# A change to a kernel

A Trainium2 kernel in raw Bass for eight cores. Each change is traced through the code before it is run; then its result is given, and at the end why.

## The inputs

From the reference program:

~~~python
kernel_name = 'mk_seq_postln_d1_jaxref_1024_58aef8'
def setup_inputs(seed: int = 0):
    np.random.seed(seed)
    _w = jnp.asarray
    def _L0_attn_setup():
        import jax, jax.numpy as jnp
        import numpy as np
        B, S, D, H = (2, 2048, 1024, 16)
        HD = D // H
        def _rope_cos_sin(seq_len, head_dim, base=10000.0):
            i = jnp.arange(head_dim // 2, dtype=jnp.float32)
            theta = base ** (-2.0 * i / head_dim)
            m = jnp.arange(seq_len, dtype=jnp.float32)
            ang = jnp.outer(m, theta)
            return (jnp.cos(ang), jnp.sin(ang))
        def _apply_rope(x, cos, sin):
            xr = x[..., 0::2]
            xi = x[..., 1::2]
            c = cos[None, :, None, :]
            s = sin[None, :, None, :]
            out_r = xr * c - xi * s
            out_i = xr * s + xi * c
            return jnp.stack([out_r, out_i], axis=-1).reshape(x.shape)
        key = jax.random.key(seed)
        ks = jax.random.split(key, 7)
        sc = 1.0 / np.sqrt(D)
        return {'x': jax.random.normal(ks[0], (B, S, D), dtype=jnp.float32), 'wq_w': jax.random.normal(ks[1], (D, D), dtype=jnp.float32) * sc, 'wq_b': jax.random.normal(ks[2], (D,), dtype=jnp.float32) * 0.01, 'wk_w': jax.random.normal(ks[3], (D, D), dtype=jnp.float32) * sc, 'wk_b': jax.random.normal(ks[4], (D,), dtype=jnp.float32) * 0.01, 'wv_w': jax.random.normal(ks[5], (D, D), dtype=jnp.float32) * sc, 'wv_b': jax.random.normal(ks[6], (D,), dtype=jnp.float32) * 0.01}
    _L0_attn_in = _L0_attn_setup()
    def _L0_ffn_setup():
        import jax, jax.numpy as jnp
        import numpy as np
        FP8_MAX = 448.0
        SCALE = 1.0
        _FP8_DTYPE = getattr(jnp, 'float8_e4m3fn', jnp.float16)
        def quantize_e4m3(t, scale):
            return jnp.clip(t / scale, -FP8_MAX, FP8_MAX).astype(_FP8_DTYPE)
        key = jax.random.key(seed)
        kx, kw = jax.random.split(key)
        B, N, C, F = (8, 4096, 1024, 1024)
        x = jax.random.normal(kx, (B, N, C), dtype=jnp.float32)
        weight = jax.random.normal(kw, (F, C), dtype=jnp.float32) * 0.02
        bias = jnp.zeros((F,), dtype=jnp.float32)
        return {'x': x, 'weight': weight, 'bias': bias}
    _L0_ffn_in = _L0_ffn_setup()
    _d = {
        "L0_attn_x": _L0_attn_in["x"],
        "L0_attn_wq_w": _L0_attn_in["wq_w"],
        "L0_attn_wq_b": _L0_attn_in["wq_b"],
        "L0_attn_wk_w": _L0_attn_in["wk_w"],
        "L0_attn_wk_b": _L0_attn_in["wk_b"],
        "L0_attn_wv_w": _L0_attn_in["wv_w"],
        "L0_attn_wv_b": _L0_attn_in["wv_b"],
        "L0_ffn_weight": _L0_ffn_in["weight"],
        "L0_ffn_bias": _L0_ffn_in["bias"],
    }
    _x0 = _d["L0_attn_x"]
    _d["L0_attn_x"] = jax.random.normal(jax.random.fold_in(jax.random.key(seed), 1), (8, 2048, 1024), dtype=_x0.dtype)
    del _x0
    return _d
~~~

## The kernel

This version passes the check below. Parts that the changes do not touch are left out, as marked.

~~~python
import numpy as np
import ml_dtypes
import concourse.bass as bass
import concourse.mybir as mybir
from concourse.bass_utils import run_bass_kernel_spmd
from contextlib import ExitStack
F32 = mybir.dt.float32
BF16 = mybir.dt.bfloat16
F8 = mybir.dt.float8e4
AF = mybir.ActivationFunctionType
ALU = mybir.AluOpType
B, S, D, H, HD = 8, 2048, 1024, 16, 64
NT = S // 128
NC = D // 128
NP = H // 2
SHIFT = -8.0
EPS = 1e-5
SWAP = [k ^ 1 for k in range(32)]
NB = 32
NSTEP = NB * NT
SPLIT = 28
def block_of(b):
    if b < 16:
        return b // 8, (b % 8) // 2, b % 2
    if b < SPLIT:
        return 2 + b % 4 // 2, (b - 16) // 4, b % 2
    return 2 + b % 2, 3, (b - SPLIT) // 2
def q_block(p, c):
    return 8 * (p // 2) + 2 * c + p % 2 if p < 4 else 16 + 4 * c + p - 4
JOBS = []
JIDX = {}
FILL = {}
JEND = {}
MMS = {"K": 8, "Q": 8, "V": 16, "T": 4, "F": 8}
def place(job, n0, n1):
    j = len(JOBS)
    JOBS.append(job)
    JIDX[job] = j
    total = MMS[job[0]]
    lo = 0
    for n in range(n0, n1):
        hi = total * (n - n0 + 1) // (n1 - n0)
        if hi > lo:
            FILL.setdefault(n, []).append((j, lo, hi))
            lo = hi
    JEND[j] = n1 - 1
def place_run(jobs, n0, n1):
    ticks = 8 * len(jobs)
    t = 0
    for n in range(n0, n1):
        end = ticks * (n - n0 + 1) // (n1 - n0)
        while t < end:
            job, lo = jobs[t // 8], t % 8
            hi = min(8, lo + end - t)
            w = MMS[job[0]] // 8
            if lo == 0:
                JIDX[job] = len(JOBS)
                JOBS.append(job)
            j = JIDX[job]
            FILL.setdefault(n, []).append((j, lo * w, hi * w))
            t += hi - lo
            if hi == 8:
                JEND[j] = n
for _lo in range(0, 8, 2):
    for _job in (("K", 0, 0), ("Q", 0, 0)):
        if _lo == 0:
            JIDX[_job] = len(JOBS)
            JOBS.append(_job)
            JEND[JIDX[_job]] = -1
        FILL.setdefault(-1, []).append((JIDX[_job], _lo, _lo + 2))
for _n, _jobs in ((0, [("V", 0, 0), ("V", 0, 1)]), (1, [("K", 1, 0)]),
                  (2, [("Q", 1, 0), ("K", 0, 1)]), (3, [("V", 0, 2), ("V", 0, 3)]), (4, [("K", 1, 1)]),
                  (5, [("Q", 0, 1)]), (6, [("K", 0, 2)]), (7, [("V", 0, 4), ("V", 0, 5)]), (8, [("K", 1, 2)]),
                  (9, [("Q", 1, 1)]), (10, [("K", 0, 3)]), (11, [("V", 0, 6), ("V", 0, 7)]), (12, [("K", 1, 3)])):
    for _job in _jobs:
        place(_job, _n, _n + 1)
FIRST = len(JOBS)
_run = [("Q", _p, _c) for _c in (2, 3) for _p in (0, 1)]
for _g in (1, 2):
    _run += [("K", 2 * _g, _c) for _c in range(4)] + [("Q", 2 * _g, 0)] + [("V", _g, _i) for _i in range(8)]
    _run += [("K", 2 * _g + 1, _c) for _c in range(4)] + [("Q", 2 * _g + 1, 0)]
    if _g == 1:
        _run += [("Q", _p, _c) for _c in range(1, 4) for _p in (2, 3)]
place_run(_run, 13, 256)
_run = [("K", 6, _c) for _c in range(4)] + [("Q", 6, 0)] + [("V", 3, _i) for _i in range(8)]
_run += [("K", 7, _c) for _c in range(4)] + [("Q", 7, 0)]
place_run(_run, 256, 304)
place_run([("Q", _p, 1) for _p in range(4, 8)], 304, 332)
GROUPS = []
BN1, YQ, Y1, BN2, OUT, RS1, RS2 = {}, {}, {}, {}, {}, {}, {}
def at(table, n, what):
    table.setdefault(n, []).append(what)
def layernorm1(tiles, bn, rs, y):
    GROUPS.append(tuple(tiles))
    at(RS1, rs, len(GROUPS) - 1)
    for k, t in enumerate(tiles):
        at(BN1, min(bn + k, 514), t)
        at(Y1, min(y + k, 517), t)
def transpose(t, n):
    place(("T", t, 0), n, n + 1)
    place(("T", t, 1), n, n + 1)
def second(t, bn, rs, out):
    at(BN2, bn, t)
    at(RS2, rs, t)
    at(OUT, out, t)
for _t, _n in ((0, 322), (2, 330), (4, 386), (6, 396), (8, 450), (10, 458), (12, 482)):
    layernorm1((_t, _t + 1), _n, _n + 4, _n + 5)
def tile(t, n, a, b):
    for half in range(2):
        place(("T", t + 1, half), n, n + a)
        place(("F", t, half), n + a, n + a + b)
        n += a + b
place(("T", 0, 0), 333, 335)
# ... lines 114 to 132 left out
tile(12, 506, 1, 2)
place(("F", 13, 0), 512, 513)
place(("F", 13, 1), 515, 516)
for _t in range(12):
    _n = JEND[JIDX["F", _t, 1]]
    second(_t, _n + 1, _n + 4, _n + 5)
second(12, 512, 514, 515)
second(13, 517, 518, 519)
TAIL = 14
layernorm1((14, 15), 514, 515, 517)
for _t in (14, 15):
    at(YQ, 516, _t)
    transpose(_t, 518)
for _k, _t in enumerate((14, 15)):
    for _c2 in range(2):
        place(("F", _t, _c2), 519 + _k, 520 + _k)
    second(_t, 519 + _k, 520 + _k, 521 + _k)
NEND = 527
EVAC = {}
for _j in range(len(JOBS)):
    at(EVAC, JEND[_j], _j)
GROUP_OF = {t: gi for gi, ts in enumerate(GROUPS) for t in ts}
def on_act(j):
    kind = JOBS[j][0]
    return (j < FIRST and kind in "KQ" and j != 1) or (kind == "T" and JOBS[j][1] >= TAIL and JOBS[j][2] == 1)
def in_scores(j):
    return JOBS[j][0] == "T" and JOBS[j][1] >= TAIL
BANK, BEFORE = {}, {}
# ... lines 161 to 164 left out
DVE_EVACS = np.cumsum([0 if on_act(j) else 1 for j in range(len(JOBS))]).tolist()
ACT_EVACS = np.cumsum([1 if on_act(j) else 0 for j in range(len(JOBS))]).tolist()
UNITS = [j for j, job in enumerate(JOBS) if job[0] in "KQ"]
UNIT = {JOBS[j]: u for u, j in enumerate(UNITS)}
PV_AT = {}
for _n in range(NSTEP + 2):
# ... lines 171 to 175 left out
NORM_AT = {16 * (b + 1) + 1: b for b in range(NB)}
NRM_READ, NRM_DONE = [], []
for _b in range(NB):
    _base = NRM_DONE[-1] if _b else 0
    NRM_READ.append(_base + (3 if _b >= SPLIT else 2))
    NRM_DONE.append(NRM_READ[-1] + 1)
NQ = 16
QUANT_AT = {60 + 12 * q: q for q in range(NQ)}
def needs(t):
    return 19 + 4 * (t // 4) if t < 12 else 29 + 2 * ((t - 12) // 2)
def build_nc():
    nc = bass.Bass("TRN2", target_bir_lowering=False)
    def hin(name, shape, dt=F32):
        return nc.dram_tensor(name, list(shape), dt, kind="ExternalInput").ap()
    x_h = hin("x", (4, 128, 4, D))
    xt_h = hin("xTc", (4, 128, NC, 512))
# ... lines 192 to 198 left out
    bf_h = hin("bfrep", (128, D))
    tab_h = hin("tab", (128, 4, 2, 512), BF16)
    eyb_h = hin("eyebf", (128, 128), BF16)
    out_h = nc.dram_tensor("out", [S, D], F32, kind="ExternalOutput").ap()
    base = 16512
    top = [base]
    def sb(name, shape, dt=F32, offset=None):
        size = int(np.prod(shape[1:])) * {F32: 4, BF16: 2, F8: 1}[dt]
        if offset is None:
            offset = top[0]
            top[0] += (size + 31) // 32 * 32
        return nc.alloc_sbuf_tensor_at(name, list(shape), dt, offset=offset)
    eyebf = sb("eyebf_s", (128, 128), BF16)
# ... lines 212 to 215 left out
    bn = sb("bn", (128, 8, 12))
    mv = sb("mv", (128, 8, 2))
    lnv = sb("lnv", (128, 8))
    rstd = sb("rstd", (128, 8))
    nmr = sb("nmr", (128, 8))
    xr = sb("xr", (128, NT, D))
    xT_at = top[0]
    xT = sb("xT", (128, 4, NC, 512), BF16)
    kT = sb("kT", (128, 2, 2, S), BF16)
    qT = sb("qT", (128, 8, 512), BF16)
    va = sb("va", (128, 2, NT, 260), BF16)
    tab = sb("tab_s", (128, 4, 2, 512), BF16)
    PT = sb("PT", (128, 4, 1024), BF16)
    wk = sb("wk", (128, 2, NC, 128), BF16)
    wq = sb("wq", (128, 4, NC, 128), BF16)
    wv_at = top[0]
    wv = sb("wv", (128, NC, 256), BF16)
    wfq = sb("wfq", (128, NC, D), BF16)
    bv_s = sb("bv_s", (128, D))
    wst_at = top[0]
    wst = sb("wst", (128, 2, 512))
    w16 = sb("w16", (128, 512))
    w8 = sb("w8", (128, 3, 512), F8)
    wd = sb("wd", (128, 512), BF16)
    on_s = sb("on_s", (128, 512))
    raw = sb("raw", (128, 2, 512), BF16)
    t1 = sb("t1", (128, 2, 512), BF16)
    t2 = sb("t2", (128, 2, 512), BF16)
    t3 = sb("t3", (128, 2, 512), BF16)
    assert top[0] <= 229344, top[0]
    zf = sb("zf", (128, 4, D), offset=xT_at)
    bf_s = sb("bf_s", (128, D), offset=wv_at)
    yqT = sb("yqT", (128, 2, NC, 128), BF16, offset=wst_at)
    yq8 = sb("yq8", (128, 2, D), F8, offset=wst_at + 4096)
    with ExitStack() as ctx:
        ps_sc = ctx.enter_context(nc.psum_tensor("ps_sc", [128, 2, 1024], F32))
        ps_pv = ctx.enter_context(nc.psum_tensor("ps_pv", [128, 2, 512], F32))
        ps_j = ctx.enter_context(nc.psum_tensor("ps_j", [128, 2, 512], F32))
        def sem(name):
            return ctx.enter_context(nc.semaphore(name))
        ld_bias, ld_eye, ld_bf, ld_wv, ld_bvr = map(sem, ("ld_bias", "ld_eye", "ld_bf", "ld_wv", "ld_bvr"))
        ld_bv0 = sem("ld_bv0")
        ld_tab = [sem("ld_tab%d" % c) for c in range(4)]
        ld_wk = [sem("ld_wk%d" % c) for c in range(2)]
        ld_wq = [sem("ld_wq%d" % c) for c in range(4)]
        ld_x0 = [sem("ld_x0_%d" % k) for k in range(4)]
        ld_x = [sem("ld_x%d" % c) for c in range(4)]
        ld_xr = [sem("ld_xr%d" % c) for c in range(4)]
        ld_wf = [sem("ld_wf%d" % c) for c in range(2)]
        ones_ok, eye8_ok, warm_ok = map(sem, ("ones_ok", "eye8_ok", "warm_ok"))
        job_mm, dve_out, act_out = map(sem, ("job_mm", "dve_out", "act_out"))
        rope = sem("rope")
        sc_done, exp_done, pv_done, nrm = map(sem, ("sc_done", "exp_done", "pv_done", "nrm"))
        wq_dve = sem("wq_dve")
        bn1, rs1, y_ok, yq_pool, yq_dve, ybf = map(sem, ("bn1", "rs1", "y_ok", "yq_pool", "yq_dve", "ybf"))
        bn2, rs2, nm_ok, o_act = map(sem, ("bn2", "rs2", "nm_ok", "o_act"))
        st_out = [sem("st_out%d" % c) for c in range(4)]
        block = ctx.enter_context(nc.Block())
        def bank_of(j):
            if in_scores(j):
                _, t, half = JOBS[j]
                return ps_sc.ap()[:, t - TAIL, half * 512:half * 512 + 512]
            return ps_j.ap()[:, BANK[j], :]
        def evicted(e, j):
            if on_act(j):
                e.wait_ge(act_out, ACT_EVACS[j])
            else:
                e.wait_ge(dve_out, DVE_EVACS[j])
        def bank_free(e, j):
            if in_scores(j):
                e.wait_ge(exp_done, NSTEP)
            elif BEFORE[j] is not None:
                evicted(e, BEFORE[j])
        def yq_ready(e, i):
            if i < TAIL:
                e.wait_ge(yq_pool, i + 1)
            else:
                e.wait_ge(yq_dve, i - TAIL + 1)
        @block.sync
        def _(e):
            e.dma_start(out=bk_s[:], in_=bk_h).then_inc(ld_bias, 16)
            e.dma_start(out=bq_s[:], in_=bq_h).then_inc(ld_bias, 16)
            e.wait_ge(ld_x0[0], 16)
            e.dma_start(out=tab[:, 0], in_=tab_h[:, 0]).then_inc(ld_tab[0], 16)
            e.wait_ge(ld_x0[3], 16)
            e.dma_start(out=bv_s[:, 0:256], in_=bv_h[:, 0:256]).then_inc(ld_bv0, 16)
            e.wait_ge(ld_wq[1], 16)
            e.dma_start(out=tab[:, 1], in_=tab_h[:, 1]).then_inc(ld_tab[1], 16)
            e.wait_ge(ld_x[1], 16)
            e.dma_start(out=tab[:, 2], in_=tab_h[:, 2]).then_inc(ld_tab[2], 16)
            e.wait_ge(ld_x[2], 16)
            e.dma_start(out=tab[:, 3], in_=tab_h[:, 3]).then_inc(ld_tab[3], 16)
            e.wait_ge(ld_x[3], 16)
            e.dma_start(out=bv_s[:, 256:1024], in_=bv_h[:, 256:1024]).then_inc(ld_bvr, 16)
            e.dma_start(out=eyebf[:], in_=eyb_h).then_inc(ld_eye, 16)
            def load_wf(q):
                if q >= 2:
                    e.wait_ge(wq_dve, 6 * (q - 2) + 4)
                e.dma_start(out=wst[:, q % 2, :], in_=wf_h[q]).then_inc(ld_wf[q % 2], 16)
            e.wait_ge(sc_done, 40)
            load_wf(0)
            load_wf(1)
            for q in range(2, NQ):
                load_wf(q)
            e.wait_ge(job_mm, JIDX["V", 3, 7] + 1)
            e.dma_start(out=bf_s[:], in_=bf_h).then_inc(ld_bf, 16)
            for i in range(NT):
                e.wait_ge(o_act, i + 1)
                e.dma_start(out=out_h[i * 128:(i + 1) * 128, :], in_=zf[:, i % 4, :]).then_inc(st_out[i % 4], 16)
            for c in range(4):
                e.wait_ge(st_out[c], 64)
        @block.gpsimd
        def _(e):
            e.dma_start(out=wk[:, 0], in_=wk_h[0]).then_inc(ld_wk[0], 16)
            e.dma_start(out=xT[:, 0, 0:2], in_=xt_h[0, :, 0:2]).then_inc(ld_x0[0], 16)
            e.dma_start(out=wq[:, 0], in_=wq_h[0]).then_inc(ld_wq[0], 16)
            for k in range(1, 4):
                e.dma_start(out=xT[:, 0, 2 * k:2 * k + 2], in_=xt_h[0, :, 2 * k:2 * k + 2]).then_inc(ld_x0[k], 16)
            e.dma_start(out=wv[:], in_=wv_h[0]).then_inc(ld_wv, 16)
            e.dma_start(out=wk[:, 1], in_=wk_h[1]).then_inc(ld_wk[1], 16)
            e.dma_start(out=wq[:, 1], in_=wq_h[1]).then_inc(ld_wq[1], 16)
            e.memset(va.ap().rearrange("p b t (h d) -> p (b t h) d", d=65)[:, :, 64:65], 1.0).then_inc(ones_ok, 1)
            for c in range(1, 4):
                e.dma_start(out=xT[:, c], in_=xt_h[c]).then_inc(ld_x[c], 16)
            for c in range(4):
                e.dma_start(out=xr[:, 4 * c:4 * c + 4, :], in_=x_h[c]).then_inc(ld_xr[c], 16)
            def load_k(p):
                e.wait_ge(job_mm, JIDX["K", p - 2, 3] + 1)
                e.dma_start(out=wk[:, p % 2], in_=wk_h[p]).then_inc(ld_wk[p % 2], 16)
            def load_q(p):
                if p >= 4:
                    e.wait_ge(job_mm, JIDX["Q", p - 4, 3] + 1)
                e.dma_start(out=wq[:, p % 4], in_=wq_h[p]).then_inc(ld_wq[p % 4], 16)
            for g in range(1, 4):
                load_k(2 * g)
                e.wait_ge(job_mm, JIDX["V", g - 1, 7] + 1)
                e.dma_start(out=wv[:], in_=wv_h[g]).then_inc(ld_wv, 16)
                load_k(2 * g + 1)
                load_q(2 * g)
                load_q(2 * g + 1)
            e.wait_ge(wq_dve, 6 * NQ)
            for gi, ts in enumerate(GROUPS):
                for i in ts:
                    e.wait_ge(y_ok, i + 1 if i < TAIL else NT)
                    if i < TAIL:
                        if i >= 2:
                            e.wait_ge(job_mm, JIDX["T", i - 2, 1] + 1)
                        e.tensor_copy(yq8[:, i % 2, :], xr[:, i, :], saturate=False).then_inc(yq_pool, 1)
                if gi == 0:
                    e.wait_ge(ld_bf, 16)
                for i in ts:
                    if i < TAIL:
                        e.wait_ge(yq_pool, i + 1)
                    e.tensor_add(xr[:, i, :], xr[:, i, :], bf_s[:]).then_inc(ybf, 1)
        @block.tensor
        def _(e):
            e.wait_ge(ones_ok, 1)
            def job_part(j, lo, hi):
# ... lines 374 to 378 left out
                if kind in "KQ":
                    _, p, c = job
                    w = wk[:, p % 2] if kind == "K" else wq[:, p % 4]
                    if lo == 0:
                        if kind == "K":
                            e.wait_ge(ld_wk[p % 2], 16 * (p // 2 + 1))
                        else:
                            e.wait_ge(ld_wq[p % 4], 16 * (p // 4 + 1))
                        if c:
                            e.wait_ge(ld_x[c], 16)
                    for cc in range(lo, hi):
                        if j == 0 and cc % 2 == 0:
                            e.wait_ge(ld_x0[cc // 2], 16)
                        i = e.matmul(ps, w[:, cc, :], xT[:, c, cc, :],
                                     start=(cc == 0), stop=(cc == NC - 1))
                elif kind == "V":
                    _, g, v = job
# ... lines 396 to 399 left out
                    for m in range(lo, hi):
                        st, cc = 2 * v + m // 8, m % 8
                        i = e.matmul(ps[:, (m // 8) * 256:(m // 8 + 1) * 256],
                                     xT[:, st // 4, cc, (st % 4) * 128:(st % 4 + 1) * 128], wv[:, cc, :],
                                     start=(m == 0), stop=(m == 15), skip_group_check=True)
                elif kind == "T":
                    _, t, half = job
                    if lo == 0:
                        yq_ready(e, t)
                        e.wait_ge(eye8_ok, 1)
                    for m in range(lo, hi):
                        ct = 4 * half + m
                        i = e.matmul(ps[:, m * 128:(m + 1) * 128], yq8[:, t % 2, ct * 128:(ct + 1) * 128],
                                     eye8[:], start=True, stop=True)
                else:
                    _, t, c2 = job
                    if lo == 0:
                        evicted(e, JIDX["T", t, 0])
                        evicted(e, JIDX["T", t, 1])
                        e.wait_ge(wq_dve, 6 * NQ)
                    for cc in range(lo, hi):
                        i = e.matmul(ps, yqT[:, t % 2, cc, :], wfq[:, cc, c2 * 512:(c2 + 1) * 512],
                                     start=(cc == 0), stop=(cc == NC - 1))
                if hi == total:
                    i.then_inc(job_mm, 1)
            def scores(n):
                b, kt = n // NT, n % NT
                g, qc, hp = block_of(b)
                if n >= 2:
                    e.wait_ge(exp_done, n - 1)
                if b < SPLIT:
                    if kt == 0:
                        e.wait_ge(rope, 4 * (UNIT["Q", 2 * g + hp, qc] + 1))
                    if kt % 4 == 0 and qc == 0:
                        e.wait_ge(rope, 4 * (UNIT["K", 2 * g + hp, kt // 4] + 1))
                    for half in range(2):
                        r0 = half * 64
                        i = e.matmul(ps_sc[:, n % 2, half * 512:(half + 1) * 512],
                                     kT[r0:r0 + 64, g % 2, hp, kt * 128:(kt + 1) * 128],
                                     qT[r0:r0 + 64, q_block(2 * g + hp, qc) % 8, :],
                                     start=True, stop=True, tile_position=(r0, 0))
                else:
                    q0 = 256 * hp
                    if kt == 0:
                        e.wait_ge(rope, 4 * (UNIT["Q", 2 * g, qc] + 1))
                        e.wait_ge(rope, 4 * (UNIT["Q", 2 * g + 1, qc] + 1))
                    for m in range(4):
                        pr, half = m // 2, m % 2
                        r0 = half * 64
                        i = e.matmul(ps_sc[:, n % 2, half * 512 + pr * 256:half * 512 + pr * 256 + 256],
                                     kT[r0:r0 + 64, g % 2, pr, kt * 128:(kt + 1) * 128],
                                     qT[r0:r0 + 64, q_block(2 * g + pr, qc) % 8, q0:q0 + 256],
                                     start=True, stop=True, tile_position=(r0, 0))
                i.then_inc(sc_done, 1)
            def pv(n):
                b, kt = n // NT, n % NT
# ... lines 456 to 478 left out
        def _(e):
            def rstd_of(mv_sem, mv_count, s0, k, rs_sem, rs_count):
                e.wait_ge(mv_sem, mv_count)
                e.activation(lnv[:, s0:s0 + k], mv[:, s0:s0 + k, 1], AF.Ln, bias=EPS, scale=1.0).then_inc(rs_sem, 1)
                e.wait_ge(rs_sem, rs_count + 1)
                e.activation(rstd[:, s0:s0 + k], lnv[:, s0:s0 + k], AF.Exp, bias=0.0, scale=-0.5).then_inc(rs_sem, 1)
            e.wait_ge(warm_ok, 1)
            e.activation(lnv[:, 0:1], lnv[:, 0:1], AF.Exp, bias=0.0, scale=1.0)
            for n in range(-1, NEND):
                if 0 <= n < NSTEP:
                    e.wait_ge(sc_done, n + 1)
                    if n >= 4:
                        e.wait_ge(pv_done, n - 3)
                    e.activation(PT[:, n % 4, :], ps_sc[:, n % 2, :], AF.Exp,
                                 bias=SHIFT, scale=0.125).then_inc(exp_done, 1)
                for j in EVAC.get(n, ()):
                    if on_act(j):
                        e.wait_ge(job_mm, j + 1)
                        if JOBS[j][0] == "T":
                            _, t, half = JOBS[j]
                            e.wait_ge(job_mm, JIDX["F", t - 2, 1] + 1)
                            e.activation(yqT.ap()[:, t % 2, 4 * half:4 * half + 4, :],
                                         bank_of(j).rearrange("p (c t) -> p c t", t=128),
                                         AF.Copy, bias=0.0, scale=1.0).then_inc(act_out, 1)
                        else:
                            kind, p, c = JOBS[j]
                            u = UNIT[JOBS[j]]
                            if u == 0:
                                e.wait_ge(ld_bias, 32)
                            if u >= 2:
                                e.wait_ge(rope, 4 * (u - 2) + 2)
                            bias_s = bk_s if kind == "K" else bq_s
                            e.activation(raw[:, u % 2, :], bank_of(j), AF.Identity,
                                         bias=bias_s[:, p:p + 1], scale=1.0).then_inc(act_out, 1)
                for gi in RS1.get(n, ()):
                    ts = GROUPS[gi]
                    rstd_of(bn1, 3 * (ts[-1] + 1), ts[0] % 4, len(ts), rs1, 2 * gi)
                for t in RS2.get(n, ()):
                    rstd_of(bn2, 3 * (t + 1), 4 + t % 4, 1, rs2, 2 * t)
                for i in OUT.get(n, ()):
                    s = 4 + i % 4
                    e.wait_ge(nm_ok, i + 1)
                    e.activation(zf[:, i % 4, :], zf[:, i % 4, :], AF.Identity,
                                 bias=nmr[:, s:s + 1], scale=rstd[:, s:s + 1]).then_inc(o_act, 1)
        @block.vector
        def _(e):
            e.memset(lnv[:, 0:1], 0.0).then_inc(warm_ok, 1)
            def evac(j):
                job = JOBS[j]
                kind = job[0]
                ps = bank_of(j)
                e.wait_ge(job_mm, j + 1)
                if kind in "KQ":
                    _, p, c = job
                    u = UNIT[job]
                    if u == 1:
                        e.wait_ge(ld_bias, 32)
                    else:
                        e.wait_ge(rope, 4 * (u - 2) + 2)
                    bias_s = bk_s if kind == "K" else bq_s
                    e.tensor_scalar_add(raw[:, u % 2, :], ps, bias_s[:, p:p + 1]).then_inc(dve_out, 1)
                elif kind == "V":
                    _, g, v = job
                    if g == 0:
                        e.wait_ge(ld_bv0, 16)
                    else:
                        e.wait_ge(ld_bvr, 16)
                    if g >= 2:
                        e.wait_ge(pv_done, 128 * (g - 1))
                    e.wait_ge(ones_ok, 1)
                    dst = va.ap()[:, g % 2, 2 * v:2 * v + 2, :].rearrange("p t (h d) -> p t h d", d=65)[:, :, :, 0:64]
                    bv = bv_s.ap()[:, g * 256:(g + 1) * 256].rearrange("p (o h d) -> p o h d", o=1, d=64)
                    e.tensor_add(dst, ps.rearrange("p (t h d) -> p t h d", t=2, d=64),
                                 bv.to_broadcast([128, 2, 4, 64])).then_inc(dve_out, 1)
                elif kind == "T":
                    _, t, half = job
                    if t >= 2:
                        e.wait_ge(job_mm, JIDX["F", t - 2, 1] + 1)
                    elif t == 0:
                        e.wait_ge(wq_dve, 6 * NQ)
                    e.tensor_copy(yqT.ap()[:, t % 2, 4 * half:4 * half + 4, :],
                                  ps.rearrange("p (c t) -> p c t", t=128)).then_inc(dve_out, 1)
                else:
                    _, t, c2 = job
                    e.wait_ge(ybf, t + 1)
                    if t >= 4:
                        e.wait_ge(st_out[t % 4], 16 * (t // 4))
                    e.tensor_add(zf[:, t % 4, c2 * 512:(c2 + 1) * 512], ps,
                                 xr[:, t, c2 * 512:(c2 + 1) * 512]).then_inc(dve_out, 1)
            def rope_unit(u):
                kind, p, c = JOBS[UNITS[u]]
                g = p // 2
                evicted(e, UNITS[u])
                e.wait_ge(ld_tab[c], 16)
                if u >= 2:
                    e.wait_ge(rope, 4 * (u - 1))
                e.tensor_mul(t1[:, u % 2, :], raw[:, u % 2, :], tab[:, c, 0, :]).then_inc(rope, 1)
                e.tensor_mul(t2[:, u % 2, :], raw[:, u % 2, :], tab[:, c, 1, :]).then_inc(rope, 1)
                e.wait_ge(rope, 4 * u + 2)
                e.stream_shuffle(t3.ap()[:, u % 2, :].bitcast(F32), t2.ap()[:, u % 2, :].bitcast(F32),
                                 mask=SWAP).then_inc(rope, 1)
                e.wait_ge(rope, 4 * u + 3)
                if kind == "K":
                    if g >= 2:
                        e.wait_ge(sc_done, 128 * (g - 1))
                    dst = kT[:, g % 2, p % 2, c * 512:(c + 1) * 512]
                else:
                    if g >= 1:
                        e.wait_ge(sc_done, 16 * (q_block(p, c) - 7))
                    dst = qT[:, q_block(p, c) % 8, :]
                e.tensor_add(dst, t1[:, u % 2, :],
                             t3[:, u % 2, :]).then_inc(rope, 1)
            def norm(b):
                g, qc, hp = block_of(b)
                k = NRM_DONE[b - 1] if b else 0
                rc = rc_s.ap().rearrange("p (h t one) -> p h t one", h=2, one=1)
                acc = ps_pv.ap()[:, :, 0:260].rearrange("p h (t d) -> p h t d", d=65)
                e.wait_ge(pv_done, (b + 1) * NT)
                if b:
                    e.wait_ge(nrm, k)
                e.reciprocal(rc, acc[:, :, :, 64:65]).then_inc(nrm, 1)
                e.wait_ge(nrm, k + 1)
                if b < SPLIT:
                    on = on_s.ap().rearrange("p (h t d) -> p h t d", h=2, t=4)
                    e.tensor_mul(on, acc[:, :, :, 0:64], rc.to_broadcast([128, 2, 4, 64])).then_inc(nrm, 1)
                    e.wait_ge(nrm, k + 2)
                    e.wait_ge(ld_xr[qc], 16)
                    c0 = (4 * g + 2 * hp) * 64
                    xsl = xr.ap()[:, qc * 4:qc * 4 + 4, c0:c0 + 128].rearrange("p t (h d) -> p h t d", h=2)
                    e.tensor_add(xsl, xsl, on).then_inc(nrm, 1)
                else:
                    on = on_s.ap().rearrange("p (q r h d) -> p h r q d", q=2, r=2, h=2)
                    for h in range(2):
                        e.tensor_mul(on[:, h], acc[:, h, :, 0:64].rearrange("p (r q) d -> p r q d", r=2),
                                     rc[:, h].rearrange("p (r q) one -> p r q one", r=2).to_broadcast(
                                         [128, 2, 2, 64])).then_inc(nrm, 1)
                    e.wait_ge(nrm, k + 3)
                    t0 = 12 + 2 * hp
                    xsl = xr[:, t0:t0 + 2, g * 256:(g + 1) * 256]
                    e.tensor_add(xsl, xsl, on_s.ap().rearrange("p (q c) -> p q c", q=2)).then_inc(nrm, 1)
            def quant(q):
                w = wst[:, q % 2, :]
                k = 6 * q
                e.wait_ge(ld_wf[q % 2], 16 * (q // 2 + 1))
                if q:
                    e.wait_ge(wq_dve, k)
                e.tensor_scalar(w16[:], w, 0.0625, 28.0, ALU.mult, ALU.min).then_inc(wq_dve, 1)
                e.tensor_scalar(w8[:, 0, :], w, 1.0, -1.0, ALU.min, ALU.max, saturate=False).then_inc(wq_dve, 1)
                e.wait_ge(wq_dve, k + 1)
                e.tensor_scalar(w8[:, 1, :], w16[:], -28.0, 1.0, ALU.max, ALU.mult,
                                saturate=False).then_inc(wq_dve, 1)
                e.tensor_scalar(w8[:, 2, :], w16[:], 0.0625, -0.0625, ALU.min, ALU.max,
                                saturate=False).then_inc(wq_dve, 1)
                e.wait_ge(wq_dve, k + 4)
                e.tensor_sub(wd[:], w8[:, 1, :], w8[:, 2, :]).then_inc(wq_dve, 1)
                e.wait_ge(wq_dve, k + 5)
                e.scalar_tensor_tensor(wfq[:, q // 2, (q % 2) * 512:(q % 2 + 1) * 512], wd[:], 16.0, w8[:, 0, :],
                                       ALU.mult, ALU.add).then_inc(wq_dve, 1)
            def bn_tile(src, slot, done, count):
                e.bn_stats(bn[:, slot, 0:6], src[:, 0:512]).then_inc(done, 1)
                e.bn_stats(bn[:, slot, 6:12], src[:, 512:1024]).then_inc(done, 1)
                e.wait_ge(done, count + 2)
                e.bn_aggr(mv[:, slot, :], bn[:, slot, :]).then_inc(done, 1)
            def first_norm(i):
                s = i % 4
                e.wait_ge(rs1, 2 * (GROUP_OF[i] + 1))
                if i >= TAIL:
                    e.wait_ge(yq_dve, i - TAIL + 1)
                e.tensor_scalar(xr[:, i, :], xr[:, i, :], mv[:, s, 0:1], rstd[:, s:s + 1],
                                ALU.subtract, ALU.mult).then_inc(y_ok, 1)
            def last_fp8(i):
                s = i % 4
                e.wait_ge(rs1, 2 * (GROUP_OF[i] + 1))
                e.wait_ge(job_mm, JIDX["T", i - 2, 1] + 1)
                e.tensor_scalar(yq8[:, i % 2, :], xr[:, i, :], mv[:, s, 0:1], rstd[:, s:s + 1],
                                ALU.subtract, ALU.mult, saturate=False).then_inc(yq_dve, 1)
            for n in range(-1, NEND):
                for j in EVAC.get(n, ()):
                    if not on_act(j):
                        evac(j)
                    if j in UNITS and n not in NORM_AT:
                        rope_unit(UNITS.index(j))
                if n in NORM_AT:
                    norm(NORM_AT[n])
                    for j in EVAC.get(n, ()):
                        if j in UNITS:
                            rope_unit(UNITS.index(j))
                if n == 50:
                    e.wait_ge(ld_eye, 16)
                    e.tensor_copy(eye8[:], eyebf[:], saturate=False).then_inc(eye8_ok, 1)
                if n in QUANT_AT:
                    quant(QUANT_AT[n])
                for i in BN1.get(n, ()):
                    e.wait_ge(nrm, NRM_DONE[needs(i)])
                    if i >= 4:
                        e.wait_ge(y_ok, i - 3)
                    bn_tile(xr[:, i, :], i % 4, bn1, 3 * i)
                for i in YQ.get(n, ()):
                    last_fp8(i)
                for i in Y1.get(n, ()):
                    first_norm(i)
                for i in BN2.get(n, ()):
                    evicted(e, JIDX["F", i, 1])
                    if i >= 4:
                        e.wait_ge(o_act, i - 3)
                    bn_tile(zf[:, i % 4, :], 4 + i % 4, bn2, 3 * i)
                for i in OUT.get(n, ()):
                    s = 4 + i % 4
                    e.wait_ge(rs2, 2 * (i + 1))
                    e.scalar_tensor_tensor(nmr[:, s:s + 1], mv[:, s, 0:1], -1.0, rstd[:, s:s + 1],
                                           ALU.mult, ALU.mult).then_inc(nm_ok, 1)
    return nc
def _host_prep(L0_attn_wq_w, L0_attn_wq_b, L0_attn_wk_w, L0_attn_wk_b,
               L0_attn_wv_w, L0_attn_wv_b, L0_ffn_weight, L0_ffn_bias):
    def columns(w, width):
        a = np.asarray(w).T.reshape(NC, 128, D // width, width)
        return np.ascontiguousarray(a.transpose(2, 1, 0, 3))
# ... lines 696 to 712 left out
    tab = np.ascontiguousarray(np.stack([cos, sin], axis=2).astype(ml_dtypes.bfloat16))
    eyebf = np.eye(128, dtype=ml_dtypes.bfloat16)
# ... lines 715 to 732 left out
~~~

## The check

Each version is built for the chip and then run in the instruction-level simulator with its race detector on. The run must end, and the outputs must be finite and agree with the reference within bounds. A version can fail by a data race, a semaphore race, a deadlock, NaN or inf, wrong values, a read of memory that it has not written, or a refusal by the build. The simulator fills memory that was never written with NaN and refuses most reads of bytes that still belong to an earlier tile.

## Change 1, to the kernel above

~~~diff
--- before.py
+++ after.py
@@ -31,7 +31,7 @@
 JIDX = {}
 FILL = {}
 JEND = {}
-MMS = {"K": 8, "Q": 8, "V": 16, "T": 4, "F": 8}
+MMS = {"K": 8, "Q": 8, "V": 16, "T": 4, "F": 9}
 def place(job, n0, n1):
     j = len(JOBS)
     JOBS.append(job)
@@ -61,13 +61,8 @@
             t += hi - lo
             if hi == 8:
                 JEND[j] = n
-for _lo in range(0, 8, 2):
-    for _job in (("K", 0, 0), ("Q", 0, 0)):
-        if _lo == 0:
-            JIDX[_job] = len(JOBS)
-            JOBS.append(_job)
-            JEND[JIDX[_job]] = -1
-        FILL.setdefault(-1, []).append((JIDX[_job], _lo, _lo + 2))
+place(("K", 0, 0), -1, 0)
+place(("Q", 0, 0), -1, 0)
 for _n, _jobs in ((0, [("V", 0, 0), ("V", 0, 1)]), (1, [("K", 1, 0)]),
                   (2, [("Q", 1, 0), ("K", 0, 1)]), (3, [("V", 0, 2), ("V", 0, 3)]), (4, [("K", 1, 1)]),
                   (5, [("Q", 0, 1)]), (6, [("K", 0, 2)]), (7, [("V", 0, 4), ("V", 0, 5)]), (8, [("K", 1, 2)]),
@@ -90,12 +85,13 @@
 BN1, YQ, Y1, BN2, OUT, RS1, RS2 = {}, {}, {}, {}, {}, {}, {}
 def at(table, n, what):
     table.setdefault(n, []).append(what)
-def layernorm1(tiles, bn, rs, y):
+def layernorm1(tiles, bn, rs, yq):
     GROUPS.append(tuple(tiles))
     at(RS1, rs, len(GROUPS) - 1)
     for k, t in enumerate(tiles):
-        at(BN1, min(bn + k, 514), t)
-        at(Y1, min(y + k, 517), t)
+        at(BN1, bn[k], t)
+        at(YQ, yq[k], t)
+        at(Y1, yq[k] + 1, t)
 def transpose(t, n):
     place(("T", t, 0), n, n + 1)
     place(("T", t, 1), n, n + 1)
@@ -103,8 +99,13 @@
     at(BN2, bn, t)
     at(RS2, rs, t)
     at(OUT, out, t)
-for _t, _n in ((0, 322), (2, 330), (4, 386), (6, 396), (8, 450), (10, 458), (12, 482)):
-    layernorm1((_t, _t + 1), _n, _n + 4, _n + 5)
+layernorm1((0, 1), (322, 323), 328, (329, 330))
+layernorm1((2, 3), (330, 331), 336, (340, 348))
+layernorm1((4, 5), (386, 387), 392, (393, 394))
+layernorm1((6, 7), (402, 403), 408, (412, 426))
+layernorm1((8, 9), (450, 451), 455, (456, 457))
+layernorm1((10, 11), (460, 461), 468, (474, 484))
+layernorm1((12, 13), (483, 484), 489, (491, 498))
 def tile(t, n, a, b):
     for half in range(2):
         place(("T", t + 1, half), n, n + a)
@@ -135,13 +136,12 @@
 place(("F", 13, 1), 515, 516)
 for _t in range(12):
     _n = JEND[JIDX["F", _t, 1]]
-    second(_t, _n + 1, _n + 4, _n + 5)
+    second(_t, _n + 1, _n + 5, _n + 7)
 second(12, 512, 514, 515)
 second(13, 517, 518, 519)
 TAIL = 14
-layernorm1((14, 15), 514, 515, 517)
+layernorm1((14, 15), (514, 514), 515, (516, 516))
 for _t in (14, 15):
-    at(YQ, 516, _t)
     transpose(_t, 518)
 for _k, _t in enumerate((14, 15)):
     for _c2 in range(2):
@@ -180,7 +180,7 @@
     NRM_READ.append(_base + (3 if _b >= SPLIT else 2))
     NRM_DONE.append(NRM_READ[-1] + 1)
 NQ = 16
-QUANT_AT = {60 + 12 * q: q for q in range(NQ)}
+QUANT_AT = {68 + 16 * (q // 2) + 6 * (q % 2): q for q in range(NQ)}
 def needs(t):
     return 19 + 4 * (t // 4) if t < 12 else 29 + 2 * ((t - 12) // 2)
 def build_nc():
@@ -228,7 +228,6 @@
     PT = sb("PT", (128, 4, 1024), BF16)
     wk = sb("wk", (128, 2, NC, 128), BF16)
     wq = sb("wq", (128, 4, NC, 128), BF16)
-    wv_at = top[0]
     wv = sb("wv", (128, NC, 256), BF16)
     wfq = sb("wfq", (128, NC, D), BF16)
     bv_s = sb("bv_s", (128, D))
@@ -238,13 +237,15 @@
     w8 = sb("w8", (128, 3, 512), F8)
     wd = sb("wd", (128, 512), BF16)
     on_s = sb("on_s", (128, 512))
+    sel = sb("sel", (128, 128), BF16)
+    bf3 = sb("bf3", (128, D), BF16)
+    one3 = sb("one3", (128, 3))
     raw = sb("raw", (128, 2, 512), BF16)
-    t1 = sb("t1", (128, 2, 512), BF16)
-    t2 = sb("t2", (128, 2, 512), BF16)
-    t3 = sb("t3", (128, 2, 512), BF16)
+    t1 = sb("t1", (128, 512), BF16)
+    t2 = sb("t2", (128, 512), BF16)
+    t3 = sb("t3", (128, 512), BF16)
     assert top[0] <= 229344, top[0]
     zf = sb("zf", (128, 4, D), offset=xT_at)
-    bf_s = sb("bf_s", (128, D), offset=wv_at)
     yqT = sb("yqT", (128, 2, NC, 128), BF16, offset=wst_at)
     yq8 = sb("yq8", (128, 2, D), F8, offset=wst_at + 4096)
     with ExitStack() as ctx:
@@ -253,12 +254,13 @@
         ps_j = ctx.enter_context(nc.psum_tensor("ps_j", [128, 2, 512], F32))
         def sem(name):
             return ctx.enter_context(nc.semaphore(name))
+        bias3 = sem("bias3")
         ld_bias, ld_eye, ld_bf, ld_wv, ld_bvr = map(sem, ("ld_bias", "ld_eye", "ld_bf", "ld_wv", "ld_bvr"))
         ld_bv0 = sem("ld_bv0")
         ld_tab = [sem("ld_tab%d" % c) for c in range(4)]
         ld_wk = [sem("ld_wk%d" % c) for c in range(2)]
         ld_wq = [sem("ld_wq%d" % c) for c in range(4)]
-        ld_x0 = [sem("ld_x0_%d" % k) for k in range(4)]
+        ld_x0 = [sem("ld_x0_%d" % k) for k in range(2)]
         ld_x = [sem("ld_x%d" % c) for c in range(4)]
         ld_xr = [sem("ld_xr%d" % c) for c in range(4)]
         ld_wf = [sem("ld_wf%d" % c) for c in range(2)]
@@ -267,7 +269,7 @@
         rope = sem("rope")
         sc_done, exp_done, pv_done, nrm = map(sem, ("sc_done", "exp_done", "pv_done", "nrm"))
         wq_dve = sem("wq_dve")
-        bn1, rs1, y_ok, yq_pool, yq_dve, ybf = map(sem, ("bn1", "rs1", "y_ok", "yq_pool", "yq_dve", "ybf"))
+        bn1, rs1, y_ok, yq_ok = map(sem, ("bn1", "rs1", "y_ok", "yq_ok"))
         bn2, rs2, nm_ok, o_act = map(sem, ("bn2", "rs2", "nm_ok", "o_act"))
         st_out = [sem("st_out%d" % c) for c in range(4)]
         block = ctx.enter_context(nc.Block())
@@ -286,18 +288,13 @@
                 e.wait_ge(exp_done, NSTEP)
             elif BEFORE[j] is not None:
                 evicted(e, BEFORE[j])
-        def yq_ready(e, i):
-            if i < TAIL:
-                e.wait_ge(yq_pool, i + 1)
-            else:
-                e.wait_ge(yq_dve, i - TAIL + 1)
         @block.sync
         def _(e):
             e.dma_start(out=bk_s[:], in_=bk_h).then_inc(ld_bias, 16)
             e.dma_start(out=bq_s[:], in_=bq_h).then_inc(ld_bias, 16)
-            e.wait_ge(ld_x0[0], 16)
+            e.wait_ge(ld_wk[0], 16)
             e.dma_start(out=tab[:, 0], in_=tab_h[:, 0]).then_inc(ld_tab[0], 16)
-            e.wait_ge(ld_x0[3], 16)
+            e.wait_ge(ld_wq[0], 16)
             e.dma_start(out=bv_s[:, 0:256], in_=bv_h[:, 0:256]).then_inc(ld_bv0, 16)
             e.wait_ge(ld_wq[1], 16)
             e.dma_start(out=tab[:, 1], in_=tab_h[:, 1]).then_inc(ld_tab[1], 16)
@@ -312,13 +309,12 @@
                 if q >= 2:
                     e.wait_ge(wq_dve, 6 * (q - 2) + 4)
                 e.dma_start(out=wst[:, q % 2, :], in_=wf_h[q]).then_inc(ld_wf[q % 2], 16)
-            e.wait_ge(sc_done, 40)
+            e.dma_start(out=wst.ap().rearrange("p a b -> p (a b)"), in_=bf_h).then_inc(ld_bf, 16)
+            e.wait_ge(bias3, 19)
             load_wf(0)
             load_wf(1)
             for q in range(2, NQ):
                 load_wf(q)
-            e.wait_ge(job_mm, JIDX["V", 3, 7] + 1)
-            e.dma_start(out=bf_s[:], in_=bf_h).then_inc(ld_bf, 16)
             for i in range(NT):
                 e.wait_ge(o_act, i + 1)
                 e.dma_start(out=out_h[i * 128:(i + 1) * 128, :], in_=zf[:, i % 4, :]).then_inc(st_out[i % 4], 16)
@@ -327,10 +323,9 @@
         @block.gpsimd
         def _(e):
             e.dma_start(out=wk[:, 0], in_=wk_h[0]).then_inc(ld_wk[0], 16)
-            e.dma_start(out=xT[:, 0, 0:2], in_=xt_h[0, :, 0:2]).then_inc(ld_x0[0], 16)
+            for k in range(2):
+                e.dma_start(out=xT[:, 0, 4 * k:4 * k + 4], in_=xt_h[0, :, 4 * k:4 * k + 4]).then_inc(ld_x0[k], 16)
             e.dma_start(out=wq[:, 0], in_=wq_h[0]).then_inc(ld_wq[0], 16)
-            for k in range(1, 4):
-                e.dma_start(out=xT[:, 0, 2 * k:2 * k + 2], in_=xt_h[0, :, 2 * k:2 * k + 2]).then_inc(ld_x0[k], 16)
             e.dma_start(out=wv[:], in_=wv_h[0]).then_inc(ld_wv, 16)
             e.dma_start(out=wk[:, 1], in_=wk_h[1]).then_inc(ld_wk[1], 16)
             e.dma_start(out=wq[:, 1], in_=wq_h[1]).then_inc(ld_wq[1], 16)
@@ -353,20 +348,6 @@
                 load_k(2 * g + 1)
                 load_q(2 * g)
                 load_q(2 * g + 1)
-            e.wait_ge(wq_dve, 6 * NQ)
-            for gi, ts in enumerate(GROUPS):
-                for i in ts:
-                    e.wait_ge(y_ok, i + 1 if i < TAIL else NT)
-                    if i < TAIL:
-                        if i >= 2:
-                            e.wait_ge(job_mm, JIDX["T", i - 2, 1] + 1)
-                        e.tensor_copy(yq8[:, i % 2, :], xr[:, i, :], saturate=False).then_inc(yq_pool, 1)
-                if gi == 0:
-                    e.wait_ge(ld_bf, 16)
-                for i in ts:
-                    if i < TAIL:
-                        e.wait_ge(yq_pool, i + 1)
-                    e.tensor_add(xr[:, i, :], xr[:, i, :], bf_s[:]).then_inc(ybf, 1)
         @block.tensor
         def _(e):
             e.wait_ge(ones_ok, 1)
@@ -387,8 +368,8 @@
                         if c:
                             e.wait_ge(ld_x[c], 16)
                     for cc in range(lo, hi):
-                        if j == 0 and cc % 2 == 0:
-                            e.wait_ge(ld_x0[cc // 2], 16)
+                        if j == 0 and cc % 4 == 0:
+                            e.wait_ge(ld_x0[cc // 4], 16)
                         i = e.matmul(ps, w[:, cc, :], xT[:, c, cc, :],
                                      start=(cc == 0), stop=(cc == NC - 1))
                 elif kind == "V":
@@ -405,7 +386,7 @@
                 elif kind == "T":
                     _, t, half = job
                     if lo == 0:
-                        yq_ready(e, t)
+                        e.wait_ge(yq_ok, t + 1)
                         e.wait_ge(eye8_ok, 1)
                     for m in range(lo, hi):
                         ct = 4 * half + m
@@ -417,9 +398,13 @@
                         evicted(e, JIDX["T", t, 0])
                         evicted(e, JIDX["T", t, 1])
                         e.wait_ge(wq_dve, 6 * NQ)
-                    for cc in range(lo, hi):
-                        i = e.matmul(ps, yqT[:, t % 2, cc, :], wfq[:, cc, c2 * 512:(c2 + 1) * 512],
-                                     start=(cc == 0), stop=(cc == NC - 1))
+                        e.wait_ge(bias3, 19)
+                    for m in range(lo, hi):
+                        if m == 0:
+                            i = e.matmul(ps, sel[:], bf3[:, c2 * 512:(c2 + 1) * 512], start=True, stop=False)
+                        else:
+                            i = e.matmul(ps, yqT[:, t % 2, m - 1, :], wfq[:, m - 1, c2 * 512:(c2 + 1) * 512],
+                                         start=False, stop=(m == NC))
                 if hi == total:
                     i.then_inc(job_mm, 1)
             def scores(n):
@@ -560,7 +545,7 @@
                                   ps.rearrange("p (c t) -> p c t", t=128)).then_inc(dve_out, 1)
                 else:
                     _, t, c2 = job
-                    e.wait_ge(ybf, t + 1)
+                    e.wait_ge(y_ok, t + 1)
                     if t >= 4:
                         e.wait_ge(st_out[t % 4], 16 * (t // 4))
                     e.tensor_add(zf[:, t % 4, c2 * 512:(c2 + 1) * 512], ps,
@@ -570,12 +555,12 @@
                 g = p // 2
                 evicted(e, UNITS[u])
                 e.wait_ge(ld_tab[c], 16)
-                if u >= 2:
-                    e.wait_ge(rope, 4 * (u - 1))
-                e.tensor_mul(t1[:, u % 2, :], raw[:, u % 2, :], tab[:, c, 0, :]).then_inc(rope, 1)
-                e.tensor_mul(t2[:, u % 2, :], raw[:, u % 2, :], tab[:, c, 1, :]).then_inc(rope, 1)
+                if u >= 1:
+                    e.wait_ge(rope, 4 * u)
+                e.tensor_mul(t1[:], raw[:, u % 2, :], tab[:, c, 0, :]).then_inc(rope, 1)
+                e.tensor_mul(t2[:], raw[:, u % 2, :], tab[:, c, 1, :]).then_inc(rope, 1)
                 e.wait_ge(rope, 4 * u + 2)
-                e.stream_shuffle(t3.ap()[:, u % 2, :].bitcast(F32), t2.ap()[:, u % 2, :].bitcast(F32),
+                e.stream_shuffle(t3.ap().bitcast(F32), t2.ap().bitcast(F32),
                                  mask=SWAP).then_inc(rope, 1)
                 e.wait_ge(rope, 4 * u + 3)
                 if kind == "K":
@@ -586,8 +571,8 @@
                     if g >= 1:
                         e.wait_ge(sc_done, 16 * (q_block(p, c) - 7))
                     dst = qT[:, q_block(p, c) % 8, :]
-                e.tensor_add(dst, t1[:, u % 2, :],
-                             t3[:, u % 2, :]).then_inc(rope, 1)
+                e.tensor_add(dst, t1[:],
+                             t3[:]).then_inc(rope, 1)
             def norm(b):
                 g, qc, hp = block_of(b)
                 k = NRM_DONE[b - 1] if b else 0
@@ -639,33 +624,58 @@
                 e.bn_stats(bn[:, slot, 6:12], src[:, 512:1024]).then_inc(done, 1)
                 e.wait_ge(done, count + 2)
                 e.bn_aggr(mv[:, slot, :], bn[:, slot, :]).then_inc(done, 1)
+            def fp8(i):
+                s = i % 4
+                e.wait_ge(rs1, 2 * (GROUP_OF[i] + 1))
+                if i >= 2:
+                    e.wait_ge(job_mm, JIDX["T", i - 2, 1] + 1)
+                else:
+                    e.wait_ge(wq_dve, 6 * NQ)
+                e.tensor_scalar(yq8[:, i % 2, :], xr[:, i, :], mv[:, s, 0:1], rstd[:, s:s + 1],
+                                ALU.subtract, ALU.mult, saturate=False).then_inc(yq_ok, 1)
             def first_norm(i):
                 s = i % 4
-                e.wait_ge(rs1, 2 * (GROUP_OF[i] + 1))
-                if i >= TAIL:
-                    e.wait_ge(yq_dve, i - TAIL + 1)
+                e.wait_ge(yq_ok, i + 1)
                 e.tensor_scalar(xr[:, i, :], xr[:, i, :], mv[:, s, 0:1], rstd[:, s:s + 1],
                                 ALU.subtract, ALU.mult).then_inc(y_ok, 1)
-            def last_fp8(i):
-                s = i % 4
-                e.wait_ge(rs1, 2 * (GROUP_OF[i] + 1))
-                e.wait_ge(job_mm, JIDX["T", i - 2, 1] + 1)
-                e.tensor_scalar(yq8[:, i % 2, :], xr[:, i, :], mv[:, s, 0:1], rstd[:, s:s + 1],
-                                ALU.subtract, ALU.mult, saturate=False).then_inc(yq_dve, 1)
+            def split_bias(h):
+                b, left, part, to = wst[:, h, :], w16[:], wd[:], bf3[:, h * 512:(h + 1) * 512]
+                k = 3 + 8 * h
+                e.wait_ge(bias3, k)
+                e.tensor_copy(part, b).then_inc(bias3, 1)
+                e.wait_ge(bias3, k + 1)
+                e.tensor_scalar(to, part, one3[:, 0:1], None, ALU.mult).then_inc(bias3, 1)
+                e.tensor_sub(left, b, part).then_inc(bias3, 1)
+                for r in (1, 2):
+                    e.wait_ge(bias3, k + 3 * r)
+                    e.tensor_copy(part, left).then_inc(bias3, 1)
+                    e.wait_ge(bias3, k + 3 * r + 1)
+                    e.scalar_tensor_tensor(to, part, one3[:, r:r + 1], to, ALU.mult, ALU.add).then_inc(bias3, 1)
+                    if r == 1:
+                        e.tensor_sub(left, left, part).then_inc(bias3, 1)
+            late = []
             for n in range(-1, NEND):
                 for j in EVAC.get(n, ()):
                     if not on_act(j):
                         evac(j)
-                    if j in UNITS and n not in NORM_AT:
-                        rope_unit(UNITS.index(j))
+                    if j in UNITS:
+                        late.append(UNITS.index(j))
                 if n in NORM_AT:
                     norm(NORM_AT[n])
-                    for j in EVAC.get(n, ()):
-                        if j in UNITS:
-                            rope_unit(UNITS.index(j))
-                if n == 50:
+                if n < 16 or n >= NSTEP or n % 16 not in (15, 0):
+                    for u in late:
+                        rope_unit(u)
+                    late = []
+                if n == 38:
                     e.wait_ge(ld_eye, 16)
                     e.tensor_copy(eye8[:], eyebf[:], saturate=False).then_inc(eye8_ok, 1)
+                    e.tensor_copy(one3[:, 0:3], eyebf[:, 0:3]).then_inc(bias3, 1)
+                    e.memset(sel[:], 0.0).then_inc(bias3, 1)
+                    e.wait_ge(bias3, 2)
+                    e.memset(sel[0:3, :], 1.0).then_inc(bias3, 1)
+                    e.wait_ge(ld_bf, 16)
+                if n in (42, 55):
+                    split_bias(n // 55)
                 if n in QUANT_AT:
                     quant(QUANT_AT[n])
                 for i in BN1.get(n, ()):
@@ -674,7 +684,7 @@
                         e.wait_ge(y_ok, i - 3)
                     bn_tile(xr[:, i, :], i % 4, bn1, 3 * i)
                 for i in YQ.get(n, ()):
-                    last_fp8(i)
+                    fp8(i)
                 for i in Y1.get(n, ()):
                     first_norm(i)
                 for i in BN2.get(n, ()):
~~~

### Trace

1. Hunks in order.
 - `MMS["F"]` 8 to 9.
 - K00 and Q00 are placed whole at step -1.
 - `layernorm1` takes explicit step lists; `YQ` now holds every tile and `Y1` is one step later.
 - `second` steps move; `QUANT_AT` becomes 68 + 16*(q//2) + 6*(q%2).
 - SBUF: `bf_s` goes; `sel`, `bf3`, `one3` are new; `t1`, `t2`, `t3` become single.
 - Semaphores: `bias3` and `yq_ok` are new; `yq_pool`, `yq_dve`, `ybf` go; `ld_x0` has two entries.
 - Sync: waits on `ld_wk[0]` and `ld_wq[0]`, bias load into `wst`, then `bias3` >= 19.
 - GpSimd: two xT pieces; the quantise/bias loop is removed.
 - PE: `ld_x0[cc // 4]`, `yq_ok`, bias matmul in F.
 - DVE: F evacuation waits `y_ok`; rope uses single buffers; `fp8`, `first_norm`, `split_bias`; rope units go into `late` and are flushed only if `n < 16 or n >= NSTEP or n % 16 not in (15, 0)`.

2. F jobs. `place` divides 9 over its steps and `job_part` runs m from lo to hi. m=0 issues `sel` x `bf3` with start=True over all 512 columns; m=1..8 use chunk m-1 with start=False, stop at m == NC = 8. `place_run` never holds an F, so `MMS // 8` does not meet the 9. The zero region is one whole bank and the group covers it, so accumulation is sound.

3. Bias count. At n=38 the `one3` copy and the two `sel` memsets give 3. `split_bias` gives 3 + 3 + 2 = 8 per half, at n=42 (42//55 = 0) and n=55 (1). Total 3 + 16 = 19, which is what sync and PE wait for. Inside a half: copy at k+1, product k+2, sub k+3; r=1 waits k+3, copies (k+4), waits k+4, then k+5 and k+6; r=2 waits k+6, k+7, ends k+8. Every read-after-write on `part`, `left`, `to` has a wait. The second `sel` memset waits 2, so it follows the first.

4. Bias value. `one3` columns 0..2 are identity columns, so row r of `bf3` gets the r-th bf16 piece and other rows get 0. `sel` has ones in rows 0..2. The product is hi + mid + lo in each output row: the bias. The bytes of `wst` come from `ld_bf`, waited at n=38. `w16` and `wd` are next written by quant(0) at n=68, behind `ld_wf[0]`, whose load follows `bias3` >= 19. That closes the reuse.

5. Sync waits. `ld_wk[0]` >= 16 is met by the first wk load; the second comes only after job K,0,3, itself behind the first load. `ld_wq[0]` is alike, with its reload behind Q,0,3. No wait can be met by a partial mix of two loads.

6. Space. Removed 3 x 1024 = 3072 bytes; added 256 + 2048 + 32 = 2336. The footprint shrinks by 736, so the assert holds.

7. Layer norm. `fp8(i)` waits rs1 and either T(i-2,1) or `wq_dve` 96; `first_norm` waits `yq_ok` i+1 before overwriting xr. Y1 steps 330, 331, 341, 349, 394, 395, 413, 427, 457, 458, ... rise with the tile, so `y_ok` i+1 names tile i. BN1 for tile 13 at 484 needs `y_ok` 10, issued at 458. F evacuation of t reads xr after `y_ok` t+1. The removed GpSimd block takes its own waits with it and leaves no waiter on the dropped semaphores in the printed lines.

8. Rope buffers. `t1`, `t2`, `t3` are single; unit u waits `rope` >= 4u, the end of unit u-1, before writing. `raw` still alternates and its writer waits 4(u-2)+2, which covers both readers of u-2.

9. Deferral, first question: can three units pile up so that a DVE evacuation waits for a rope still in `late`? Steps 13..255 hold 46 jobs, 5.28 steps each. Steps 256..303 hold 18 jobs, 3 ticks a step, ends 255 + ceil(8k/3): 258, 261, 263, 266, 269, ..., 293, 295, 298, 301, 303. Steps 304..331 end at 310, 317, 324, 331. Any run of steps (15, 0, 1 mod 16) holds at most one K/Q end. No pile-up. At -1, where two units end, `n < 16` flushes at once.

10. Deferral, second question: is a deferred unit needed before the norm it now sits behind? Deferred K/Q ends: 160 (Q3,3), 176 (K4,2), 240 (K5,1), 255 (Q5,0), 303 (Q7,0). Q3,3 is first read by block 15 at n=240; K4,2 in block 16 from 256; K5,1 and Q5,0 by block 17 from 272. All these have a flush well before.

11. Q7,0. The run has 18 jobs, 144 ticks over 48 steps; after 302 t = 141, after 303 t = 144, so JEND is 303. 303 % 16 = 15: `evac` runs, the rope is held. 304 % 16 = 0: held again. At 305, `NORM_AT[305]` is 18 since 16*19+1 = 305, and `norm(18)` runs before the flush. It begins `e.wait_ge(pv_done, (b + 1) * NT)` = 304, that is pv(303).

12. The consumer. `block_of(19)` gives g = 3, qc = 0, hp = 1, so `scores(304)` has kt = 0 and waits `rope` for UNIT["Q", 7, 0] before any matmul. Before the change the rope followed the evacuation in step 303, ahead of the norm; now it follows `norm(18)`.

13. Does pv(303) come ahead of scores(304) on PE? The issuing loop and `PV_AT` are left out. pv(303) must use PT of exp(303), which needs scores(303). `for _n in range(NSTEP + 2)` makes pv steps run past the last score step, two PSUM score halves let scores(n) run with only exp(n-2) done, and norm is placed two steps after a block's last score. All point to pv(303) at step 304 or 305, behind scores(304). The Trainium skill's PSUM page states that MATMULs start and complete in program order, so a pv behind a blocked score cannot overtake it.

14. With that order the circle is: PE at scores(304) waits for Q7,0's rope; that rope sits in DVE's stream behind norm(18); norm(18) waits for pv(303); pv(303) is behind scores(304) on PE. ACT cannot help, since exp(303) is already enabled and raises neither semaphore. The circle holds on every schedule.

15. Weighing: the bias path, fp8 move, buffers and space close. The rope deferral at step 303 is the one fault found, and it stops the kernel before any output. The reservation is that the PE step order is unseen; only a pv(303) issued ahead of scores(304) would save it. The forecast is a deadlock.

Verdict before the run: it deadlocks (chance of passing: 12 in 100).

### Result

The version deadlocked.

~~~text
DeadlockException: Deadlock detected!
simulate(): machine quiescent with 5 timeline(s) still parked — deadlock:
  Core 0: PE waits for DVE, DVE waits for PE.
  Core 0: PE is stuck at I-5095 (EventSemaphore, just before kernel.py:422): rope (Sem135) is 204 and must be >= 208. DVE I-11397 (TensorTensor, kernel.py:560) would add 1, but comes 11 instructions after I-11386, where DVE is stuck; 51 more instructions would add to it.
  Core 0: DVE is stuck at I-11386 (EventSemaphore, just before kernel.py:584): pv_done (Sem138) is 302 and must be >= 304. PE I-5112 (Matmult, kernel.py:450) would add 1, but comes 17 instructions after I-5095, where PE is stuck; 209 more instructions would add to it.
  Core 0: SP is stuck at I-130 (EventSemaphore, just before kernel.py:320): o_act (Sem148) is 0 and must be >= 1. ACT I-9689 (Activation, kernel.py:506) would add 1, but comes 169 instructions after I-9520, where ACT is stuck; 15 more instructions would add to it.
  Core 0: PL is stuck at I-12182 (EventSemaphore, just after kernel.py:343): barrier_Pool_Activation_PE_DVE_SP_gather (Sem96) is 0 and must be >= 4. ACT I-12173 (Drain, just after kernel.py:506) would add 1, but comes 759 instructions after I-9520, where ACT is stuck; 3 more instructions would add to it.
  Core 0: ACT is stuck at I-9520 (EventSemaphore, just before kernel.py:477): sc_done (Sem136) is 304 and must be >= 305. PE I-5098 (Matmult, kernel.py:422) would add 1, but comes 3 instructions after I-5095, where PE is stuck; 207 more instructions would add to it.
~~~

## Trying a fix

Steps 11 to 14 found this: PE's `rope` 204 of 208 is Q7,0's last add, held in `late` behind `norm(18)`, where DVE has `pv_done` 302 of 304; PE's pv instruction comes 17 after its block. Holding at 303 is the fault, so this repair releases a Q unit whose reading block is next.

~~~diff
--- before.py
+++ after.py
@@ -655,4 +655,8 @@
                         e.tensor_sub(left, left, part).then_inc(bias3, 1)
             late = []
+            def read_next(u, n):
+                kind, p, c = JOBS[UNITS[u]]
+                first = 28 + (p - 4) // 2 if p >= 4 and c == 3 else q_block(p, c)
+                return kind == "Q" and first == n // 16 + 1
             for n in range(-1, NEND):
                 for j in EVAC.get(n, ()):
@@ -663,5 +667,5 @@
                 if n in NORM_AT:
                     norm(NORM_AT[n])
-                if n < 16 or n >= NSTEP or n % 16 not in (15, 0):
+                if n < 16 or n >= NSTEP or n % 16 not in (15, 0) or any(read_next(u, n) for u in late):
                     for u in late:
                         rope_unit(u)
~~~

At 303 the test gives q_block(7, 0) = 19 = 303 // 16 + 1, so the rope runs before `norm(18)` and scores(304) is released. Its `sc_done` wait is 192, already met. Units at 160, 176 and 240 stay held; the one at 255 is held in that step and released at 256. Unit order, counts and space do not change. The main risk is a second wait circle in the later tile schedule, whose steps are partly left out, such as fp8 of tile 3 at 348. A pass is likely. Chance of passing: 82 in 100.

The patched version passed the check.

The run confirms that releasing Q,7,0 in step 303 ends the deadlock and that no second wait circle shows; it was not run on a chip. In the try, "`rope` 204 of 208 is Q7,0's last add" is false: all four of its additions were missing. The patch cures the fault and gives up the hold for a Q unit read by the next block. `read_next` passes over K units, so a K,p,0 that ended on a held step just before its block would need the same release; no printed placement makes one.

## Why change 1 failed

The rule: work that the next block's first score waits for must be issued on DVE ahead of the norm of the current block, because that norm waits for pv instructions that PE issues behind that score. The fault comes from the flush test, which looks only at the step `n` and never at the unit's first reader.

In the earlier kernel the line `if j in UNITS and n not in NORM_AT` ran such a rope in the step of its evacuation; steps 303 and 304 are not in `NORM_AT`. Both queues run in program order, so the code's own waits close the circle. A chip would hang too (not run).

The trace in hindsight. The forecast was right, and steps 11, 12 and 14 reach the real cause. The ends 258 to 303, the deferred ends 160, 176, 240, 255 and 303, the count of 19 for `bias3` and the 736 bytes recount. The lists of ends in steps 9 and 10 cover the printed placements only: the Q jobs of pairs 4 to 7 with c = 2 and 3 are placed on left-out lines, so "at most one K/Q end" is not shown for them.

Step 13 rested on left-out lines (the filling of `PV_AT` and the PE issuing loop) and inferred the order from the step counts. The result settles that doubt: both missing pv increments are behind `scores(304)`, while the scores up to 303 were issued. No second fault was named, and the patched version showed none.

To carry over. When a change holds producer work back past certain loop steps, list the jobs that end on those steps, and check that no wait issued before the release on the same engine depends on the consumer of the held work.
